# A change to a kernel

A Trainium2 kernel in Tile for eight cores. Each change is traced through the code before it is run; then its result is given, and at the end why.

## The inputs

From the reference program:

~~~python
kernel_name = 'mk_adj_preln_d2_adj_r2_1d5219'
_drawn_inputs = setup_float32
def setup_float32(seed: int=0):
    np.random.seed(seed)
    _w = jnp.asarray
    def _rec_inputs():
        import jax
        import jax.numpy as jnp
        _gk = jax.random.key(0)
        x = -0.0002928 + 1 * jax.random.normal(jax.random.fold_in(_gk, 1), (2048, 256), jnp.float32)
        _a = jax.random.bernoulli(jax.random.fold_in(_gk, 2), 0.0078125, (2048, 2048))
        _a = jnp.logical_or(_a, jnp.swapaxes(_a, -1, -2))
        _a = jnp.logical_or(_a, jnp.eye(2048, dtype=bool))
        _af = _a.astype(jnp.float32)
        _af = _af * jax.random.uniform(jax.random.fold_in(_gk, 3), (2048, 2048), jnp.float32, 0.05, 1000000000.0)
        adj = _af
        return (x, adj)
    x, adj = _rec_inputs()
    def _L0_gnn_setup():
        import jax, jax.numpy as jnp
        import numpy as np
        N_HEADS = 4
        N_HIDDEN = 256
        SLOPE = 0.01
        NEG = -1000000000.0
        key = jax.random.key(0)
        k1, k2, k3, k4 = jax.random.split(key, 4)
        N, F_IN = (4096, 256)
        h = jax.random.normal(k1, (N, F_IN), dtype=jnp.float32)
        W = jax.random.normal(k2, (F_IN, N_HIDDEN * N_HEADS), dtype=jnp.float32) * 0.05
        a = jax.random.normal(k3, (N_HEADS, 2 * N_HIDDEN, 1), dtype=jnp.float32) * 0.05
        adj_mat = jnp.where(jax.random.uniform(k4, (N, N)) < 0.01, 0.0, NEG).astype(jnp.float32)
        return {'h': h, 'adj_mat': adj_mat, 'W': W, 'a': a}
    _L0_gnn_all = _L0_gnn_setup()
    _L0_gnn_in = {k: v for k, v in _L0_gnn_all.items() if k in ('W', 'a')}
    del _L0_gnn_all
    def _L1_gnn_setup():
        import jax, jax.numpy as jnp
        import numpy as np
        N = 4096
        F_IN = 256
        F_OUT = 256
        DENSITY = 0.01
        key = jax.random.key(0)
        k_x, k_adj, k_w, k_b = jax.random.split(key, 4)
        input_features = jax.random.normal(k_x, (N, F_IN), dtype=jnp.float32)
        adj = (jax.random.uniform(k_adj, (N, N)) < DENSITY).astype(jnp.float32)
        idx = jnp.arange(N)
        adj = adj.at[idx, idx].set(1.0)
        W = jax.random.normal(k_w, (F_IN, F_OUT), dtype=jnp.float32) / np.sqrt(F_IN)
        b = jax.random.normal(k_b, (F_OUT,), dtype=jnp.float32) * 0.01
        return {'input_features': input_features, 'adj': adj, 'W': W, 'b': b}
    _L1_gnn_all = _L1_gnn_setup()
    _L1_gnn_in = {k: v for k, v in _L1_gnn_all.items() if k in ('W', 'b')}
    del _L1_gnn_all
    return {'x': x, 'adj': adj, 'L0_gnn_W': _L0_gnn_in['W'], 'L0_gnn_a': _L0_gnn_in['a'], 'L1_gnn_W': _L1_gnn_in['W'], 'L1_gnn_b': _L1_gnn_in['b']}
def setup_float32(seed=0):
    import zlib
    import numpy as np
    out = dict(_drawn_inputs(seed))
    spreads = {}
    factors = {'L1_gnn_b': 6.897}
    for name, (base, spread) in spreads.items():
        noise = np.random.default_rng([zlib.crc32(name.encode()), seed]).standard_normal(out[name].shape)
        drawn = base * np.exp(spread * noise) if base else spread * noise
        out[name] = jnp.asarray(drawn.astype(out[name].dtype))
    for name, factor in factors.items():
        out[name] = (out[name] * factor).astype(out[name].dtype)
    return out
def setup_inputs():
    return {k: jnp.asarray(v).astype(jnp.bfloat16) for k, v in setup_float32(0).items()}
~~~

## The kernel

This version passes the check below.

~~~python
import concourse.bass as bass
import concourse.tile as tile
from concourse import mybir
from concourse.libnrt import PhysicalAddress
from concourse.replica_groups import get_dma_mask_from_physical, logical_to_physical_core_id
BF = mybir.dt.bfloat16
F16 = mybir.dt.float16
F32 = mybir.dt.float32
I32 = mybir.dt.int32
ALU = mybir.AluOpType
ACT = mybir.ActivationFunctionType
AX = mybir.AxisListType
GROUPS = [list(range(8))]
N = 2048
F = 256
H = 4
NT = 16
FO = F + 1
VSQ_SAFE = (43.0 / 16.2) ** 2
KINDS = "ABAAAAABBBAAAABAABCCACACBBCCABBA"
ORDER = {
    "dve": (
        "u0 u3 u4 u14 u7 p3 u15 p0 u11 u6 p11 u12 p4 u10 p15 u5 p10 u17 p5 u9 u1 u16 p6 M0 u2 u8 p12 p2"
        " u22 u13 p16 p13 p18 u24 p22 u20 M2 R u28 u25 X p23 p19 M3 p21 u30 p20 u31 p26 u29 p31 p27 E I p28 M1"
    ),
    "act": "K W0 W1 S1 c18 c19 c21 c23 E c26 c27 I",
    "pe": (
        "a0 H0 H1 V a3 a4 a11 a10 a5 a7 a14 a6 a15 a9 a12 a2 a1 a13 a8 a16"
        " a17 a18 a22 a23 a19 a21 a20 a24 a25 I"
    ),
}
LAST = (26, 31, 30, 27, 29, 28)
SENDS = (3, 4, 6, 7)
def input_shard_spec():
    core = ("core_a", "core_b", "hbm")
    return {"x": (core, None), "adj": (core, None)}
def rank_route(arm, src_rank, dst_rank):
    base = arm.logical - arm.logical % 8
    node = arm.node_id_4
    src = PhysicalAddress.from_phys(logical_to_physical_core_id(base + src_rank, node))
    dst = PhysicalAddress.from_phys(logical_to_physical_core_id(base + dst_rank, node))
    return dst.pnc, dst.rid, get_dma_mask_from_physical(src.phys, dst.phys)
def kernel(tc, ins, outs):
    nc = tc.nc
    x, adj, W, a = ins["x"], ins["adj"], ins["L0_gnn_W"], ins["L0_gnn_a"]
    W1, b1 = ins["L1_gnn_W"], ins["L1_gnn_b"]
    out = outs[0]
    with tc.sbuf_pool(name="sb", bufs=1) as sb, tc.psum_pool(name="ps", bufs=1) as ps, tc.sbuf_pool(
        name="wk", bufs=4
    ) as wk:
        def bank(tag, shape, dt=F32, nm="pw"):
            return ps.tile(shape, dt, tag=tag, name=nm)
        xt = sb.tile([128, 2, F], BF, name="xt")
        nc.sync.dma_start(out=xt[:], in_=x[:, :].rearrange("(p t) f -> p t f", t=2))
        Wt = sb.tile([128, 2, H * F], BF, name="Wt")
        for ft in range(2):
            nc.sync.dma_start(out=Wt[:, ft, :], in_=W[ft * 128 : (ft + 1) * 128, :])
        a16 = sb.tile([16, 128], BF, name="a16")
        nc.sync.dma_start(out=a16[:], in_=a[:, :, :].flatten().rearrange("(r p) -> r p", p=128))
        adjall = sb.tile([128, 2, N], BF, name="adjall")
        adjt = [[adjall[:, t, c * 1024 : (c + 1) * 1024] for c in range(2)] for t in range(2)]
        adjr = adj[:, :].rearrange("(p t) j -> p t j", t=2)
        for t, lo, hi in ((0, 0, 1024), (0, 1024, 2048), (1, 0, 1024), (1, 1024, 1536), (1, 1536, 2048)):
            nc.sync.dma_start(out=adjall[:, t, lo:hi], in_=adjr[:, t, lo:hi])
        W1t = sb.tile([128, 2, F], BF, name="W1t")
        nc.sync.dma_start(out=W1t[:], in_=W1[:, :].rearrange("(t p) f -> p t f", p=128))
        b1t = sb.tile([128, F], BF, name="b1t")
        nc.sync.dma_start(out=b1t[:], in_=b1[:].unsqueeze(0).to_broadcast([128, F]))
        core = nc.sync.partition_id()
        def j_tile(k):
            return 2 * (k % 8) + k // 8
        def adj_block(src, t, jt):
            r = jt // 2
            s = (r % 4) * 256 + jt % 2
            return src[t][r // 4][:, s : s + 255 : 2]
        nc.scalar.preload_act_table_set("natural_log_exp_and_others")
        identt = sb.tile([128, 128], BF, name="identt")
        nc.gpsimd.memset(identt[:], 0.0)
        nc.gpsimd.affine_select(
            out=identt[:], in_=identt[:], compare_op=ALU.not_equal, fill=1.0,
            base=0, pattern=[[-1, 128]], channel_multiplier=1,
        )
        ident = identt[:]
        ones = sb.tile([128, 256], BF, name="ones")
        nc.vector.memset(ones[:], 1.0)
        hone = ones[:, 0:1]
        epst = sb.tile([128, 1], F32, name="epst")
        nc.vector.memset(epst[:], 1e-5)
        mine = sb.tile([128, 2, F], BF, name="mine")
        every2 = [sb.tile([128, 8, F], BF, name=f"res{t}") for t in range(2)]
        for t in range(2):
            nc.gpsimd.memset(every2[t][:], 0.0)
        def warmup(n):
            w_ = bank("y0", [128, 256], nm="warm")
            for _ in range(n):
                nc.tensor.matmul(w_[:], lhsT=ones[:, 0:128], rhs=ones[:], start=True, stop=True)
        def ln_a(s, nm):
            st = wk.tile([128, 6], F32, tag="bnst", name="bnst")
            nc.vector.bn_stats(st[:], s)
            mv = sb.tile([128, 2], F32, name=nm + "mv")
            nc.vector.bn_aggr(mv[:], st[:])
            return mv
        def ln_b(mv, nm):
            lnv = wk.tile([128, 1], F32, tag="lnv", name="lnv")
            nc.scalar.activation(lnv[:], mv[:, 1:2], ACT.Ln, bias=epst[:])
            rstd = sb.tile([128, 1], F32, name=nm + "rstd")
            nc.scalar.activation(rstd[:], lnv[:], ACT.Exp, scale=-0.5)
            return rstd
        def ln_relu_dve(d, s, mv, rstd):
            z = wk.tile([128, F], BF, tag="lnz", name="lnz")
            nc.vector.tensor_scalar(z[:], s, mv[:, 0:1], rstd[:], op0=ALU.subtract, op1=ALU.mult)
            nc.vector.tensor_scalar(d, z[:], 0.0, None, op0=ALU.max)
        def ln_nmr(mv, rstd, nm):
            nmr = sb.tile([128, 1], F32, name=nm + "nmr")
            nc.vector.scalar_tensor_tensor(
                nmr[:], in0=mv[:, 0:1], scalar=-1.0, in1=rstd[:], op0=ALU.mult, op1=ALU.mult
            )
            return nmr
        def ln_relu_act(d, s, rstd, nmr):
            nc.scalar.activation(d, s, ACT.Relu, bias=nmr[:], scale=rstd[:])
        amx = {}
        def amax_half(t, c):
            m = wk.tile([128, 512], BF, tag=f"mx{c}", bufs=2, name="mx")
            nc.vector.tensor_tensor(m[:], adjt[t][c][:, 0:512], adjt[t][c][:, 512:1024], op=ALU.max)
            amx[t, c] = m
        def amax_more(t, lo):
            m = amx[t, 0]
            nc.vector.tensor_tensor(m[:], m[:], adjt[t][1][:, lo : lo + 512], op=ALU.max)
        diag = sb.tile([128, 2, 128], BF, name="diag")
        def amax_comb(t):
            m = amx[t, 0]
            nc.vector.tensor_tensor(m[:], m[:], amx[t, 1][:], op=ALU.max)
        def amax_fold(t, w_):
            m = amx[t, 0]
            nc.vector.tensor_tensor(m[:, 0:w_], m[:, 0:w_], m[:, w_ : 2 * w_], op=ALU.max)
        am = sb.tile([128, 2], F32, name="am")
        def amax_max(t, w_):
            nc.vector.tensor_reduce(
                am[:, t : t + 1], amx[t, 0][:, 0:w_], axis=AX.X, op=ALU.max, negate=True
            )
        def amax_diag(t):
            nc.vector.tensor_scalar(diag[:, t, :], ident, am[:, t : t + 1], 1.0, op0=ALU.mult, op1=ALU.mult)
        def true_max_attention(sl):
            ds = bass.ds
            one = lambda nm, shape, dt=BF: sb.tile(shape, dt, name="tm_" + nm)
            zero = one("zero", [128, 128])
            nc.vector.memset(zero[:], 0.0)
            hTa = AT[:].rearrange("p (k q) i -> p k (q i)", k=2).rearrange("p k (q i) -> p k q i", i=128)
            hr = one("hr", [128, F])
            hTt = one("hTt", [128, 2, 128])
            at = one("at", [128, 16, 128])
            si = one("si", [128, 1], F32)
            hq = one("hq", [128, 2, 128])
            z = one("z", [128, 16, 128], F32)
            mx = one("mx", [128, 1], F32)
            zs = one("zs", [128, 1], F32)
            E = one("E", [128, 16, 128])
            Er = one("Er", [128, 128])
            ET = one("ET", [128, 128])
            hall = one("hall", [128, NT, F])
            adjv = adjall[:].rearrange("i t (r p u) -> i t u r p", r=8, u=2)
            zf = z[:].rearrange("i q p -> i (q p)")
            def init(k):
                nc.tensor.matmul(sl[k], lhsT=zero[:], rhs=zero[:], start=True, stop=False)
            def close(k):
                nc.tensor.matmul(sl[k], lhsT=zero[:], rhs=zero[:], start=False, stop=True)
            def turn(k, src):
                nc.tensor.matmul(sl[k], lhsT=src, rhs=ident, start=True, stop=True)
            for h in range(H):
                for u in range(2):
                    nc.vector.tensor_copy(hall[:, u * 8 : u * 8 + 8, :], every[h][u][:, :, 0:F])
                with tc.For_i(0, NT, 1) as q:
                    nc.vector.tensor_copy(hr[:], hall[:, ds(q, 1), :].rearrange("p o f -> p (o f)"))
                    for ft in range(2):
                        turn(ft, hr[:, ft * 128 : (ft + 1) * 128])
                        nc.vector.tensor_copy(hTa[:, ft, ds(q, 1), :].rearrange("f o p -> f (o p)"), sl[ft])
                with tc.For_i(0, 2, 1) as t:
                    nc.vector.tensor_copy(hr[:], hv[:, ds(t, 1), h, 0:F].rearrange("p o f -> p (o f)"))
                    for ft in range(2):
                        turn(ft, hr[:, ft * 128 : (ft + 1) * 128])
                        nc.vector.tensor_copy(hTt[:, ft], sl[ft])
                    nc.vector.tensor_copy(
                        at[:].rearrange("i (u r) p -> i u r p", u=2),
                        adjv[:, ds(t, 1)].rearrange("i o u r p -> i (o u) r p"),
                    )
                    for k in range(2):
                        nc.tensor.matmul(
                            sl[0][:, 0:1], lhsT=hTt[:, k, :], rhs=aTv[:, h, k, 0:1], start=k == 0, stop=k == 1
                        )
                    nc.vector.tensor_copy(si[:], sl[0][:, 0:1])
                    with tc.For_i(0, NT, 1) as q:
                        nc.vector.tensor_copy(hq[:], hTa[:, :, ds(q, 1), :].rearrange("f k o p -> f k (o p)"))
                        for k in range(2):
                            nc.tensor.matmul(
                                sl[0], lhsT=aTv[:, h, k, 1:2].to_broadcast([128, 128]), rhs=hq[:, k],
                                start=k == 0, stop=k == 1,
                            )
                        nc.vector.tensor_scalar(
                            z[:, ds(q, 1), :].rearrange("i o p -> i (o p)"), sl[0], si[:], None, op0=ALU.add
                        )
                    nc.vector.scalar_tensor_tensor(zf, in0=zf, scalar=0.01, in1=zf, op0=ALU.mult, op1=ALU.max)
                    nc.vector.tensor_tensor(z[:], z[:], at[:], op=ALU.add)
                    nc.vector.tensor_reduce(mx[:], zf, axis=AX.X, op=ALU.max, negate=True)
                    nc.scalar.activation(E[:].rearrange("i q p -> i (q p)"), zf, ACT.Exp, bias=mx[:], accum_out=zs[:])
                    nc.vector.tensor_scalar(zs[:], zs[:], float(H), None, op0=ALU.mult)
                    nc.vector.reciprocal(zs[:], zs[:])
                    init(1)
                    init(2)
                    with tc.For_i(0, NT, 1) as q:
                        nc.vector.tensor_copy(Er[:], E[:, ds(q, 1), :].rearrange("i o p -> i (o p)"))
                        nc.vector.tensor_copy(hr[:], hall[:, ds(q, 1), :].rearrange("p o f -> p (o f)"))
                        turn(0, Er[:])
                        nc.vector.tensor_copy(ET[:], sl[0])
                        for k in range(2):
                            nc.tensor.matmul(
                                sl[1 + k], lhsT=ET[:], rhs=hr[:, k * 128 : (k + 1) * 128], start=False, stop=False
                            )
                    for k in range(2):
                        close(1 + k)
                        acc_ = x1[:, ds(t, 1), k * 128 : (k + 1) * 128].rearrange("i o f -> i (o f)")
                        nc.vector.scalar_tensor_tensor(
                            acc_, in0=sl[1 + k], scalar=zs[:], in1=acc_, op0=ALU.mult, op1=ALU.add
                        )
        sched = tc.manual_schedule(
            engines={
                mybir.EngineType.PE, mybir.EngineType.Activation, mybir.EngineType.DVE, mybir.EngineType.Pool
            }
        )
        sched.__enter__()
        warmup(14)
        mv0 = ln_a(xt[:, 0, :], "l00")
        rs0 = ln_b(mv0, "l00")
        mv1 = ln_a(xt[:, 1, :], "l01")
        rs1 = ln_b(mv1, "l01")
        z0 = [wk.tile([128, F], BF, tag="lnz", name="lnz") for t in range(2)]
        for t, (mv, rs) in enumerate(((mv0, rs0), (mv1, rs1))):
            nc.vector.tensor_scalar(z0[t][:], xt[:, t, :], mv[:, 0:1], rs[:], op0=ALU.subtract, op1=ALU.mult)
        for t in range(2):
            nc.vector.tensor_scalar(mine[:, t, :], z0[t][:], 0.0, None, op0=ALU.max)
        WT = [sb.tile([128, 8, 128], BF, name=f"WT{ft}") for ft in range(2)]
        hT = sb.tile([128, 2, F], BF, name="hT")
        pT = bank("x0", [128, 2, F], BF)
        def w_trans(ft, half, eng_copy, tag):
            p = bank(tag, [128, 4, 128], BF)
            for c in range(4):
                lo = (half * 4 + c) * 128
                nc.tensor.transpose(p[:, c, :], Wt[:, ft, lo : lo + 128], ident)
            eng_copy(WT[ft][:, half * 4 : half * 4 + 4, :], p[:])
        w_trans(0, 0, nc.scalar.copy, "x1")
        aT = sb.tile([128, 16], BF, name="aT")
        pa = bank("y1", [128, 16], BF)
        nc.tensor.transpose(pa[:], a16[:], ident[0:16, 0:16])
        nc.vector.tensor_copy(aT[:], pa[:])
        aTv = aT[:].rearrange("p (h s t) -> p h t s", h=H, s=2, t=2)
        w_trans(0, 1, nc.vector.tensor_copy, "x2")
        w_trans(1, 0, nc.scalar.copy, "x3")
        for t in range(2):
            for dt in range(2):
                nc.tensor.transpose(
                    pT[:, dt, t * 128 : (t + 1) * 128], mine[:, t, dt * 128 : (dt + 1) * 128], ident
                )
        amax_half(0, 0)
        w_trans(1, 1, nc.scalar.copy, "y2")
        nc.scalar.copy(hT[:], pT[:])
        GT = sb.tile([128, NT, 2, 128], BF, name="GT")
        AT = sb.tile([128, NT, F], BF, name="AT")
        pG = {}
        def g_trans(t, q, tag):
            p = bank(tag, [128, 4, 128], nm="pG")
            pG[t, q] = p
            for k in range(4):
                nc.tensor.matmul(
                    p[:, k, :], lhsT=adj_block(adjt, t, j_tile(q * 4 + k)), rhs=ident, start=k == 0, stop=False
                )
        def g_max(t, q):
            nc.tensor.matmul(
                pG[t, q][:], lhsT=ones[:, 0:128], rhs=diag[:, t : t + 1, :].to_broadcast([128, 4, 128]),
                start=False, stop=True,
            )
        def g_exp(t, q):
            nc.scalar.activation(GT[:, q * 4 : q * 4 + 4, t, :], pG[t, q][:], ACT.Exp)
        pv = bank("y3", [128, 2, 2 * H])
        def vmm(ft, heads):
            for h in heads:
                for dt in range(2):
                    nc.tensor.matmul(
                        pv[:, ft, h * 2 : h * 2 + 2], lhsT=WT[ft][:, h * 2 + dt, :], rhs=aTv[:, h, dt, :],
                        start=dt == 0, stop=dt == 1,
                    )
        amax_half(0, 1)
        amax_comb(0)
        g_trans(0, 2, "y1")
        vmm(0, range(H))
        vmm(1, (0, 1))
        g_trans(0, 3, "x1")
        vmm(1, (2, 3))
        V = sb.tile([128, 2, H, 2], BF, name="V")
        nc.scalar.copy(V[:].rearrange("p t h s -> p t (h s)"), pv[:])
        ssq = sb.tile([128, 1], BF, name="ssq")
        vsq = wk.tile([128, 16], F32, tag="vsq", name="vsq")
        with nc.allow_low_precision(reason="compared with a bound that has slack"):
            nc.scalar.activation(vsq[:], pv[:].rearrange("p t c -> p (t c)"), ACT.Square, accum_out=ssq[:])
        gate = sb.tile([128, 2], F32, name="gate")
        flag = sb.tile([1, 1], I32, name="flag")
        g_trans(0, 0, "x2")
        pdq = bank("x3", [128, 2 * H + 1])
        pd = pdq[:, 0 : 2 * H].rearrange("p (t h) -> p t h", t=2)
        pq = pdq[:, 2 * H : 2 * H + 1]
        for t in range(2):
            for ft in range(2):
                nc.tensor.matmul(
                    pd[:, t, :], lhsT=hT[:, ft, t * 128 : (t + 1) * 128], rhs=V[:, ft, :, 1],
                    start=ft == 0, stop=ft == 1,
                )
        hW = {}
        def h_w(t, hp, tag):
            p = hW[t, hp] = bank(tag, [128, 2, F], nm="hW")
            for ft in range(2):
                nc.tensor.matmul(
                    p[:], lhsT=hT[:, ft, t * 128 : (t + 1) * 128], rhs=Wt[:, ft, hp * 2 * F : (hp + 1) * 2 * F],
                    start=ft == 0, stop=ft == 1,
                )
        nc.tensor.matmul(pq, lhsT=ones[:, 0:128], rhs=ssq[:], start=True, stop=True)
        amax_half(1, 0)
        amax_fold(0, 256)
        nc.vector.tensor_scalar(gate[:, 0:1], pq, VSQ_SAFE, None, op0=ALU.is_le)
        nc.vector.tensor_scalar(gate[:, 1:2], pq, VSQ_SAFE, -0.99, op0=ALU.is_le, op1=ALU.mult)
        nc.vector.tensor_scalar(flag[:], gate[0:1, 0:1], 0.5, None, op0=ALU.is_lt)
        amax_fold(0, 128)
        amax_more(1, 0)
        amax_max(0, 128)
        dmine = sb.tile([128, 2, H], F32, name="dmine")
        amax_more(1, 512)
        amax_diag(0)
        amax_max(1, 512)
        amax_diag(1)
        nc.scalar.copy(dmine[:], pd)
        vmine = sb.tile([128, 2, H], F32, name="vmine")
        nc.scalar.activation(vmine[:], pd, ACT.Exp, scale=gate[:, 0:1])
        dall = sb.tile([128, 8, 8], F32, name="dall")
        hv = sb.tile([128, 2, H, FO], BF, name="hv")
        every = [[sb.tile([128, 8, FO], BF, name=f"ev{h}{t}") for t in range(2)] for h in range(H)]
        cch = tc.collective(
            replica_groups=GROUPS, shared_outs=[dall[:]] + [e[:] for eh in every for e in eh], sems=9, stream="gh"
        )
        cc = cch.__enter__()
        arrivals, waited = [], []
        def arrived():
            for sem, inc, dst in arrivals[len(waited) :]:
                waited.append(dst)
                cc.wait_inc(sem, inc, acquire=[dst])
        def share(dst, src):
            k = len(arrivals)
            inc = cc.remote_dma_broadcast_einops(dst, src, remote_sem=cc.sems[k], repeat="R p f -> S p R f")
            arrivals.append((cc.sems[k], inc, dst))
            if k == 0:
                arrived()
        def share_h(h, t):
            if h < 2:
                nc.scalar.activation(hv[:, t, h, 0:F], hW[t, 0][:, h, :], ACT.Copy, scale=vmine[:, t, h : h + 1])
            else:
                nc.gpsimd.tensor_scalar(
                    hv[:, t, h, 0:F], hw2[t][:, h - 2, :], vmine[:, t, h : h + 1], 1.0, op0=ALU.mult, op1=ALU.mult
                )
            share(every[h][t][:], hv[:, t, h, :])
        share(dall[:], dmine[:].rearrange("p t h -> p (t h)"))
        h_w(0, 0, "x0")
        hw2 = [sb.tile([128, 2, F], BF, name=f"hw2{t}") for t in range(2)]
        huge = sb.tile([128, 1], F32, name="huge")
        nc.gpsimd.tensor_scalar(huge[:], gate[:, 0:1], -1e30, 1e30, op0=ALU.mult, op1=ALU.add)
        nc.gpsimd.tensor_scalar(
            hv[:, :, :, F : F + 1], vmine[:].unsqueeze(3), float(H), huge[:], op0=ALU.mult, op1=ALU.add
        )
        share_h(0, 0)
        C = sb.tile([128, H, F], BF, name="C")
        S99 = sb.tile([128, H, F], F32, name="S99")
        pS = []
        def s_rows(hp):
            p = bank(("y2", "y1")[hp], [128, 2, F])
            pS.append(p)
            for h2 in range(2):
                for ft in range(2):
                    h = hp * 2 + h2
                    nc.tensor.matmul(
                        p[:, h2, :], lhsT=V[:, ft, h, 0:1].to_broadcast([128, 128]), rhs=hT[:, ft, :],
                        start=ft == 0, stop=ft == 1,
                    )
        s_rows(0)
        h_w(1, 0, "y0")
        g_trans(0, 1, "x3")
        g_max(0, 0)
        g_trans(1, 0, "y2")
        r = sb.tile([128, NT, H], F32, name="r")
        nd = sb.tile([128, NT, H], F32, name="nd")
        dv = dall[:].rearrange("p r (t h) -> p (r t) h", t=2)
        nc.scalar.activation(C[:, 0:2, :], pS[0][:], ACT.Exp, scale=gate[:, 1:2])
        share_h(1, 0)
        nc.scalar.activation(r[:], dv, ACT.Exp, scale=gate[:, 1:2])
        nc.gpsimd.tensor_scalar(nd[:], dv, gate[:, 1:2], 1.0, op0=ALU.mult, op1=ALU.mult)
        share_h(0, 1)
        Us, Ps = {}, {}
        def u_dve(i):
            h0, jt = i // 16 * 2, j_tile(i % 16)
            U = wk.tile([128, 2, F], BF, tag="U", bufs=8, name="U")
            for h in range(2):
                nc.vector.tensor_scalar(
                    U[:, h, :], C[:, h0 + h, :], r[:, jt, h0 + h : h0 + h + 1], 1.0, op0=ALU.mult, op1=ALU.max
                )
            Us[i] = U
        def u_act(i):
            h0, jt = i // 16 * 2, j_tile(i % 16)
            U = wk.tile([128, 2, F], BF, tag="UA", bufs=3, name="UA")
            for h in range(2):
                nc.scalar.activation(
                    U[:, h, :], S99[:, h0 + h, :], ACT.Relu, bias=nd[:, jt, h0 + h : h0 + h + 1]
                )
            nc.scalar.activation(U[:], U[:], ACT.Exp)
            Us[i] = U
        def product(i, eng):
            P = wk.tile([128, 2, F], BF, tag="P", bufs=32, name="P")
            g = GT[:, i % 16 : i % 16 + 1].rearrange("p k t i -> p k (t i)")
            eng.tensor_tensor(P[:], Us[i][:], g.to_broadcast([128, 2, F]), op=ALU.mult)
            Ps[i] = P
        pending = [(2, 0), (3, 0), (2, 1), (3, 1)]
        O = {}
        uses = [i for tok in ORDER["pe"].split() for i in [int(tok[1:] or -1)] if tok[0] == "a"] + list(LAST)
        def attend(i, h2, t):
            h, k = i // 16 * 2 + h2, i % 16
            nc.tensor.matmul(
                O[h, t][:, 0:FO], lhsT=Ps[i][:, h2, t * 128 : (t + 1) * 128], rhs=every[h][k // 8][:, k % 8, :],
                start=i in (uses[0], uses[16]), stop=i in (uses[15], uses[31]),
            )
        A = [[sb.tile([128, N // 2], BF, name=f"A{t}{c}") for c in range(2)] for t in range(2)]
        acc = sb.tile([128, 2, N // 2], BF, name="acc")
        def row_acc(t):
            nc.gpsimd.tensor_tensor(acc[:, t], A[t][0][:], A[t][1][:], op=ALU.add)
        x1 = sb.tile([128, 2, F], F32, name="x1")
        h1 = [sb.tile([128, F], BF, name=f"h1{t}") for t in range(2)]
        every1 = [sb.tile([128, 8, F], BF, name=f"ev1{t}") for t in range(2)]
        rz = sb.tile([128, 2, H], F32, name="rz")
        Y = sb.tile([128, 2, F], F32, name="Y")
        def recip(t, h):
            nc.vector.reciprocal(rz[:, t, h : h + 1], O[h, t][:, F:FO])
        def add_head(t, h):
            nc.vector.scalar_tensor_tensor(
                x1[:, t, :], in0=O[h, t][:, 0:F], scalar=rz[:, t, h : h + 1], in1=x1[:, t, :], op0=ALU.mult, op1=ALU.add
            )
        mvs = {}
        def layer_norm(t, between=lambda: None):
            st = wk.tile([128, 6], F32, tag="bnst", name="bnst")
            nc.vector.bn_stats(st[:], x1[:, t, :])
            between()
            mv = sb.tile([128, 2], F32, name=f"l1{t}mv")
            nc.vector.bn_aggr(mv[:], st[:])
            mvs[t] = mv
        zps = [sb.tile([128, F], BF, name=f"zp{t}") for t in range(2)]
        def layer_sub(t):
            nc.vector.tensor_scalar(zps[t][:], x1[:, t, :], mvs[t][:, 0:1], 0.0, op0=ALU.subtract, op1=ALU.max)
        def layer_rstd(t):
            return ln_b(mvs[t], f"l1{t}")
        def layer_out(cc, t, rs):
            if t:
                nc.vector.tensor_scalar(h1[t][:], zps[t][:], rs[:], None, op0=ALU.mult)
            else:
                nc.scalar.activation(h1[t][:], zps[t][:], ACT.Copy, scale=rs[:])
            return cc.remote_dma_broadcast_einops(
                every1[t][:], h1[t][:], remote_sem=cc.sems[t], repeat="R p f -> S p R f"
            )
        pc = []
        def colcnt(half):
            for jp in range(half * 4, half * 4 + 4):
                for k in range(2):
                    for t in range(2):
                        nc.tensor.matmul(
                            pc[0][:, jp, k, t : t + 1], lhsT=adj_block(A, t, jp * 2 + k), rhs=hone,
                            start=True, stop=True,
                        )
        pA = {}
        def a_trans(jp, tag):
            p = pA[jp] = bank(tag, [128, 2, 2, 128], BF)
            for k in range(2):
                for t in range(2):
                    nc.tensor.transpose(p[:, k, t, :], adj_block(A, t, jp * 2 + k), ident)
        def a_copy(jp, act):
            p = pA[jp]
            dst = AT[:, jp * 2 : jp * 2 + 2, :]
            if act:
                nc.scalar.copy(dst, p[:].rearrange("p k t i -> p k (t i)"))
            else:
                nc.vector.tensor_copy(dst, p[:].rearrange("p k t i -> p k (t i)"))
        g_max(1, 0)
        g_max(0, 1)
        g_trans(1, 1, "y3")
        g_max(1, 1)
        g_max(0, 2)
        g_trans(1, 2, "x0")
        g_max(1, 2)
        g_max(0, 3)
        g_trans(1, 3, "y0")
        g_max(1, 3)
        g_exp(0, 0)
        g_exp(1, 0)
        share_h(1, 1)
        for q in range(1, 4):
            for t in range(2):
                g_exp(t, q)
        def attends(i):
            for h2 in range(2):
                for t in range(2):
                    attend(i, h2, t)
        def begin(ph):
            arrived()
            if ph:
                cch.__exit__(None, None, None)
            for k, tag in enumerate((("x2", "x3", "y2", "y3"), ("y1", "x1", "x0", "y0"))[ph]):
                O[k // 2 + 2 * ph, k % 2] = bank(tag, [128, 512], nm="O")
        done, counts = set(), {"c": 0, "q": 0, "b": 0}
        def ready(eng, tok):
            kind, i = tok[0], int(tok[1:] or -1)
            if kind == "p":
                return ("u" if KINDS[i] == "A" else "c") + tok[1:] in done
            if kind == "c":
                return counts["c"] - counts["q"] < 3
            if kind == "b" and counts["b"] + 1 in SENDS and f"W{pending[0][1]}" not in done:
                return False
            if kind == "b":
                return "u" + tok[1:] in done
            if kind == "a":
                return ("b" if KINDS[i] == "B" else "p") + tok[1:] in done and (i < 16 or not pending)
            if kind == "R":
                return all(f"a{k}" in done for k in range(16))
            if kind == "E":
                return ("X" if eng == "dve" else "R") in done
            if kind == "K":
                return "V" in done
            if kind == "W":
                return f"H{i}" in done
            if kind == "S":
                return i == 0 or "K" in done
            if kind == "u" and i >= 16:
                return "K" in done
            if kind == "X":
                return "Eact" in done
            if kind == "r":
                return f"M{2 * i}" in done and f"M{2 * i + 1}" in done
            return True
        def emit(eng, tok):
            kind, i = tok[0], int(tok[1:] or -1)
            if kind == "u":
                u_dve(i)
            elif kind == "c":
                u_act(i)
                counts["c"] += 1
            elif kind == "p":
                product(i, nc.vector)
                counts["q"] += KINDS[i] == "C"
            elif kind == "b":
                product(i, nc.gpsimd)
                counts["b"] += 1
                if counts["b"] in SENDS:
                    share_h(*pending.pop(0))
            elif kind == "M":
                t, c = i // 2, i % 2
                nc.vector.tensor_scalar(A[t][c][:], adjt[t][c], 0.0, None, op0=ALU.not_equal)
            elif kind == "S":
                hs = slice(2 * i, 2 * i + 2)
                nc.scalar.activation(S99[:, hs], C[:, hs], ACT.Ln)
            elif kind == "a":
                if i in (uses[0], uses[16]):
                    begin(i // 16)
                attends(i)
            elif kind == "R":
                for h in (1, 0):
                    for t in range(2):
                        recip(t, h)
            elif kind == "E" and eng == "act":
                for t in range(2):
                    nc.scalar.activation(Y[:, t, :], O[1, t][:, 0:F], ACT.Copy, scale=rz[:, t, 1:2])
            elif kind == "E":
                for t in range(2):
                    add_head(t, 0)
            elif kind == "X":
                nc.gpsimd.tensor_tensor(x1[:], Y[:], xt[:], op=ALU.add)
            elif kind == "H":
                h_w(i, 1, ("x0", "x1")[i])
            elif kind == "V":
                s_rows(1)
            elif kind == "K":
                nc.scalar.activation(C[:, 2:4, :], pS[1][:], ACT.Exp, scale=gate[:, 1:2])
            elif kind == "W":
                nc.scalar.copy(hw2[i][:], hW[i, 1][:])
            elif kind == "r":
                row_acc(i)
            done.add(tok + eng if kind == "E" else tok)
        queues = {eng: order.split() for eng, order in ORDER.items()}
        queues["pool"] = []
        for tok in queues["dve"]:
            if tok[0] == "u" and KINDS[int(tok[1:])] == "B":
                queues["pool"].append("b" + tok[1:])
            if tok in "XI":
                queues["pool"].append(tok)
        queues["dve"].remove("X")
        queues["pool"] += ["r0", "r1"]
        while any(queues.values()):
            moved = False
            if all(q and q[0] == "I" for q in queues.values()) and "Edve" in done:
                arrived()
                unsafe = nc.values_load(
                    flag[:],
                    skip_runtime_bounds_check_because="a comparison wrote it",
                )
                slots = [bank(tag, [128, 128], nm="slot") for tag in ("x2", "x3", "y2", "y3")]
                with tc.If(unsafe > 0):
                    true_max_attention([slot[:] for slot in slots])
                for q in queues.values():
                    q.pop(0)
                moved = True
            for eng in ("pe", "pool", "act", "dve"):
                q = queues[eng]
                if q and q[0] != "I" and ready(eng, q[0]):
                    emit(eng, q.pop(0))
                    moved = True
            assert moved, queues
        cnts = sb.tile([128, 8, 2], F32, name="cnts")
        cntr = sb.tile([128, 8, 2], F32, name="cntr")
        rows = sb.tile([128, 2], F32, name="rows")
        Zb = {(t, half): sb.tile([128, 2, 128], BF, name=f"Zb{t}{half}") for t in range(2) for half in range(2)}
        for z_ in Zb.values():
            nc.gpsimd.memset(z_[:], 0.0)
        with tc.collective(
            replica_groups=GROUPS, shared_outs=[every1[0][:], every1[1][:], cntr[:]], sems=3, stream="g1"
        ) as cc:
            def last(t, heads, lo, hi):
                for h in heads:
                    for i in LAST[lo:hi]:
                        attend(i, h - 2, t)
            last(0, (3,), 0, 6)
            last(0, (2,), 0, 6)
            recip(0, 3)
            add_head(0, 3)
            recip(0, 2)
            add_head(0, 2)
            layer_norm(0)
            layer_sub(0)
            rs = layer_rstd(0)
            inc0 = layer_out(cc, 0, rs)
            last(1, (3,), 0, 6)
            last(1, (2,), 0, 6)
            recip(1, 3)
            add_head(1, 3)
            pc.append(bank("x2", [128, 8, 2, 2], nm="pc"))
            colcnt(0)
            a_trans(0, "x3")
            a_copy(0, True)
            recip(1, 2)
            add_head(1, 2)
            layer_norm(1)
            a_trans(1, "y2")
            a_copy(1, True)
            colcnt(1)
            layer_sub(1)
            rs = layer_rstd(1)
            inc1 = layer_out(cc, 1, rs)
            nc.vector.tensor_reduce(cnts[:], pc[0][:], axis=AX.X, op=ALU.add)
            incc = cc.remote_dma_broadcast_einops(
                cntr[:], cnts[:], remote_sem=cc.sems[2], rearrange="R p S f -> S p R f"
            )
            for jp, tag in ((2, "y3"), (3, "y1"), (4, "x0"), (5, "x2"), (6, "x3"), (7, "y0")):
                a_trans(jp, tag)
            for jp in range(2, 8):
                a_copy(jp, jp % 2 == 0)
            for t, inc in ((0, inc0), (1, inc1)):
                cc.wait_inc(cc.sems[t], inc, acquire=[every1[t][:]])
            cc.wait_inc(cc.sems[2], incc, acquire=[cntr[:]])
        deg = sb.tile([128, 2], F32, name="deg")
        rdeg = sb.tile([128, 2], F32, name="rdeg")
        for w_ in (512, 256, 128):
            if w_ == 256:
                nc.vector.tensor_reduce(deg[:], cntr[:].rearrange("p r t -> p t r"), axis=AX.X, op=ALU.add)
            if w_ == 128:
                nc.vector.reciprocal(rdeg[:], deg[:])
            nc.vector.tensor_tensor(acc[:, :, 0:w_], acc[:, :, 0:w_], acc[:, :, w_ : 2 * w_], op=ALU.add)
        nc.vector.tensor_reduce(rows[:], acc[:, :, 0:128], axis=AX.X, op=ALU.add)
        chunks = [(t, half) for t in range(2) for half in range(2)]
        c0, c1, d0, d1 = chunks
        Z = {}
        def z_bank(c, ft, tag):
            Z[c, ft] = bank(tag, [128, 64], nm="Z")
        def z_part(tj, c, ft, rs=range(8)):
            lo = c[0] * 128 + c[1] * 64
            for r in rs:
                nc.tensor.matmul(
                    Z[c, ft][:], lhsT=every1[tj][:, r, ft * 128 : (ft + 1) * 128],
                    rhs=AT[:, 2 * r + tj, lo : lo + 64],
                    start=tj == 0 and r == 0, stop=tj == 1 and r == 7,
                )
        for (c, ft), tag in zip(
            [(c, ft) for c in chunks for ft in range(2)], ("x1", "y1", "x0", "x2", "x3", "y0", "y2")
        ):
            z_bank(c, ft, tag)
        for rs in (range(6), range(6, 8)):
            for c, ft in Z:
                z_part(0, c, ft, rs)
        ratio = sb.tile([128, 2], F32, name="ratio")
        nc.vector.tensor_tensor(ratio[:], rows[:], rdeg[:], op=ALU.mult)
        def x1b(t):
            nc.vector.scalar_tensor_tensor(
                x1[:, t, :], in0=b1t[:], scalar=ratio[:, t : t + 1], in1=x1[:, t, :], op0=ALU.mult, op1=ALU.add
            )
        x1b(0)
        with tc.collective(replica_groups=GROUPS, shared_outs=[e[:] for e in every2], sems=4, stream="g2") as cc:
            def z_copy(c, ft):
                t, half = c
                nc.scalar.copy(Zb[c][:, ft, half * 64 : half * 64 + 64], Z[c, ft][:])
            def z_out(c, tag):
                t, half = c
                rows_ = slice(half * 64, half * 64 + 64)
                pz = bank(tag, [128, F], nm="pz")
                for ft in range(2):
                    nc.tensor.matmul(pz[:], lhsT=Zb[c][:, ft, :], rhs=W1t[:, ft, :], start=ft == 0, stop=ft == 1)
                nc.vector.scalar_tensor_tensor(
                    every2[t][rows_, 0, :], in0=pz[rows_, :], scalar=rdeg[rows_, t : t + 1], in1=x1[rows_, t, :],
                    op0=ALU.mult, op1=ALU.add,
                )
            def z_last(c, fts=(0, 1)):
                for ft in fts:
                    z_part(1, c, ft)
                    z_copy(c, ft)
            z_last(c0)
            z_last(c1)
            z_out(c0, "y3")
            x1b(1)
            z_last(d0)
            z_out(c1, "x1")
            z_bank(d1, 1, "y1")
            z_part(0, d1, 1)
            z_last(d1, (0,))
            z_out(d0, "x0")
            z_last(d1, (1,))
            z_out(d1, "x2")
            for arm in tc.SwitchCoreId([mybir.EngineType.Pool], n=128):
                rank = arm.logical % 8
                if rank:
                    pid, rid, mask = rank_route(arm, rank, 0)
                    for k, (t, half) in enumerate(chunks):
                        rows_ = slice(half * 64, half * 64 + 64)
                        cc.remote_dma(
                            every2[t][rows_, rank, :], every2[t][rows_, 0, :], remote_sem=cc.sems[k],
                            pid=pid, routing_id=rid, dma_engine_mask=mask,
                        )
                else:
                    cc.wait_entry_barrier(synchronizes=[])
                    total = sum(bin(rank_route(arm, r, 0)[2]).count("1") for r in range(1, 8))
                    for k, (t, half) in enumerate(chunks):
                        cc.wait_inc(cc.sems[k], total, acquire=[every2[t][half * 64 : half * 64 + 64]])
        sched.__exit__(None, None, None)
        outr = out[:, :].rearrange("(r p t) f -> p r t f", r=8, t=2)
        with tc.If(core == 0):
            for t, half in chunks:
                rows_ = slice(half * 64, half * 64 + 64)
                nc.sync.dma_start(out=outr[rows_, :, t, :], in_=every2[t][rows_])
~~~

## The check

Each version is built for the chip and then run in the instruction-level simulator with its race detector on. The run must end, and the outputs must be finite and agree with the reference within bounds. A version can fail by a data race, a semaphore race, a deadlock, NaN or inf, wrong values, a read of memory that it has not written, or a refusal by the build. The simulator fills memory that was never written with NaN and refuses most reads of bytes that still belong to an earlier tile. Tile gives a tile its slot at its first write; tiles of one tag take their slots in the order in which the code first writes them, while other ready work may be reordered; a deadlock over slots is found when the kernel is built. The race detector takes semaphore waits and drains, with what follows from them, as order. Queue order serves between TensorE's matmuls and transposes, except in the row-tile case below; on another engine it does not order a compute instruction's write after an earlier compute instruction's read, whatever the distance. It also counts as data races, when nothing orders them, two engines on one PSUM bank and 32-partition quadrant, reads included; two matmuls from different row tiles of one tiling mode into one bank and quadrant; and two Pool instructions in which different Q7 cores both read or both write the same 16 partitions, the cores being counted from each operand's start partition. A wait on an engine's compute instruction covers its earlier compute instructions. Most reads of SBUF or PSUM bytes last written under another tensor's name are refused, padding included.

## Change 1, to the kernel above

~~~diff
--- before.py
+++ after.py
@@ -17,19 +17,19 @@
 NT = 16
 FO = F + 1
 VSQ_SAFE = (43.0 / 16.2) ** 2
-KINDS = "ABAAAAABBBAAAABAABCCACACBBCCABBA"
+KINDS = "AAAABAAAAABAABACBCCAABACBAAABCAA"
 ORDER = {
     "dve": (
-        "u0 u3 u4 u14 u7 p3 u15 p0 u11 u6 p11 u12 p4 u10 p15 u5 p10 u17 p5 u9 u1 u16 p6 M0 u2 u8 p12 p2"
-        " u22 u13 p16 p13 p18 u24 p22 u20 M2 R u28 u25 X p23 p19 M3 p21 u30 p20 u31 p26 u29 p31 p27 E I p28 M1"
+        "M0 u1 u2 u0 u6 u4 p2 u5 M1 p0 p1 u11 p5 p11 u14 u8 u7 p14 u13 p8 p6 u19 p15 u16 p7 u10 u12 u3"
+        " u9 p3 p9 u28 u27 p12 u30 u21 u24 R u31 p27 X p18 u22 p23 p17 p19 u20 p22 p20 p31 u25 p29 E I u26 p30 M3 p26 p25 M2"
     ),
-    "act": "K W0 W1 S1 c18 c19 c21 c23 E c26 c27 I",
+    "act": "K W0 W1 S0 c15 S1 c17 c18 c23 c29 E I",
     "pe": (
-        "a0 H0 H1 V a3 a4 a11 a10 a5 a7 a14 a6 a15 a9 a12 a2 a1 a13 a8 a16"
-        " a17 a18 a22 a23 a19 a21 a20 a24 a25 I"
+        "V H0 H1 a0 a1 a2 a4 a5 a11 a6 a8 a13 a7 a14 a15 a3 a9 a10 a12 a16"
+        " a18 a21 a17 a19 a22 a20 a23 I a24 a27"
     ),
 }
-LAST = (26, 31, 30, 27, 29, 28)
+LAST = (28, 31, 29, 30, 26, 25)
 SENDS = (3, 4, 6, 7)
 def input_shard_spec():
     core = ("core_a", "core_b", "hbm")
@@ -147,6 +147,8 @@
             nc.vector.memset(zero[:], 0.0)
             hTa = AT[:].rearrange("p (k q) i -> p k (q i)", k=2).rearrange("p k (q i) -> p k q i", i=128)
             hr = one("hr", [128, F])
+            vh = one("vh", [128, 4])
+            own = one("own", [128, 2, F])
             hTt = one("hTt", [128, 2, 128])
             at = one("at", [128, 16, 128])
             si = one("si", [128, 1], F32)
@@ -166,16 +168,20 @@
                 nc.tensor.matmul(sl[k], lhsT=zero[:], rhs=zero[:], start=False, stop=True)
             def turn(k, src):
                 nc.tensor.matmul(sl[k], lhsT=src, rhs=ident, start=True, stop=True)
-            for h in range(H):
-                for u in range(2):
-                    nc.vector.tensor_copy(hall[:, u * 8 : u * 8 + 8, :], every[h][u][:, :, 0:F])
+            with tc.For_i(0, H, 1) as h:
+                nc.vector.tensor_copy(
+                    hall[:].rearrange("p (u r) f -> p u r f", u=2),
+                    evt[:, ds(h, 1), :, :, 0:F].rearrange("p o u r f -> p (o u) r f"),
+                )
+                nc.vector.tensor_copy(vh[:], aT[:, ds(h * 4, 4)])
+                nc.vector.tensor_copy(own[:], hv[:, :, ds(h, 1), 0:F].rearrange("p t o f -> p t (o f)"))
                 with tc.For_i(0, NT, 1) as q:
                     nc.vector.tensor_copy(hr[:], hall[:, ds(q, 1), :].rearrange("p o f -> p (o f)"))
                     for ft in range(2):
                         turn(ft, hr[:, ft * 128 : (ft + 1) * 128])
                         nc.vector.tensor_copy(hTa[:, ft, ds(q, 1), :].rearrange("f o p -> f (o p)"), sl[ft])
                 with tc.For_i(0, 2, 1) as t:
-                    nc.vector.tensor_copy(hr[:], hv[:, ds(t, 1), h, 0:F].rearrange("p o f -> p (o f)"))
+                    nc.vector.tensor_copy(hr[:], own[:, ds(t, 1), :].rearrange("p o f -> p (o f)"))
                     for ft in range(2):
                         turn(ft, hr[:, ft * 128 : (ft + 1) * 128])
                         nc.vector.tensor_copy(hTt[:, ft], sl[ft])
@@ -185,14 +191,14 @@
                     )
                     for k in range(2):
                         nc.tensor.matmul(
-                            sl[0][:, 0:1], lhsT=hTt[:, k, :], rhs=aTv[:, h, k, 0:1], start=k == 0, stop=k == 1
+                            sl[0][:, 0:1], lhsT=hTt[:, k, :], rhs=vh[:, k : k + 1], start=k == 0, stop=k == 1
                         )
                     nc.vector.tensor_copy(si[:], sl[0][:, 0:1])
                     with tc.For_i(0, NT, 1) as q:
                         nc.vector.tensor_copy(hq[:], hTa[:, :, ds(q, 1), :].rearrange("f k o p -> f k (o p)"))
                         for k in range(2):
                             nc.tensor.matmul(
-                                sl[0], lhsT=aTv[:, h, k, 1:2].to_broadcast([128, 128]), rhs=hq[:, k],
+                                sl[0], lhsT=vh[:, 2 + k : 3 + k].to_broadcast([128, 128]), rhs=hq[:, k],
                                 start=k == 0, stop=k == 1,
                             )
                         nc.vector.tensor_scalar(
@@ -339,9 +345,10 @@
         nc.scalar.activation(vmine[:], pd, ACT.Exp, scale=gate[:, 0:1])
         dall = sb.tile([128, 8, 8], F32, name="dall")
         hv = sb.tile([128, 2, H, FO], BF, name="hv")
-        every = [[sb.tile([128, 8, FO], BF, name=f"ev{h}{t}") for t in range(2)] for h in range(H)]
+        evt = sb.tile([128, H, 2, 8, FO], BF, name="evt")
+        every = [[evt[:, h, t] for t in range(2)] for h in range(H)]
         cch = tc.collective(
-            replica_groups=GROUPS, shared_outs=[dall[:]] + [e[:] for eh in every for e in eh], sems=9, stream="gh"
+            replica_groups=GROUPS, shared_outs=[dall[:]] + [e for eh in every for e in eh], sems=9, stream="gh"
         )
         cc = cch.__enter__()
         arrivals, waited = [], []
@@ -362,7 +369,7 @@
                 nc.gpsimd.tensor_scalar(
                     hv[:, t, h, 0:F], hw2[t][:, h - 2, :], vmine[:, t, h : h + 1], 1.0, op0=ALU.mult, op1=ALU.mult
                 )
-            share(every[h][t][:], hv[:, t, h, :])
+            share(every[h][t], hv[:, t, h, :])
         share(dall[:], dmine[:].rearrange("p t h -> p (t h)"))
         h_w(0, 0, "x0")
         hw2 = [sb.tile([128, 2, F], BF, name=f"hw2{t}") for t in range(2)]
~~~

### Trace

**Step 1. Hunks in order.**
(a) `KINDS`, `ORDER`, `LAST`: new engine assignment and queue order. They touch tags U (8 slots), UA (3), P (32), the PSUM tags of O, hW and pS, `S99[:, 0:2]`, and the points of the sends.
(b) New SBUF tiles `vh` [128,4] and `own` [128,2,256].
(c) `for h in range(H)` becomes `tc.For_i(0, H, 1)`, with copies from `evt`, `aT` and `hv` at dynamic h.
(d) `hr` is read from `own`.
(e) Two matmul operands move from `aTv` to `vh`.
(f) `evt` [128,4,2,8,257] replaces eight tiles; `every` becomes views and `shared_outs` takes them.
(g) `share` receives the view without `[:]`.

**Step 2. Are the token sets complete?** KINDS by index: B = 4, 10, 13, 16, 21, 24, 28; C = 15, 17, 18, 23, 29; the rest are A.
- Twelve A's below 16 (0–3, 5–9, 11, 12, 14) each have a u and a p. A's above are 19, 20, 22, 25, 26, 27, 30, 31, also with both.
- All five c tokens and p15, p17, p18, p23, p29 are present.
- PE has sixteen a's below 16, ten above (16–24, 27), and LAST gives 25, 26, 28–31: sixteen.
- `uses[0]`=0, `uses[15]`=12, `uses[16]`=16, `uses[31]`=25, so `start` and `stop` fall on the first and last matmul of each O.

**Step 3. Does every send happen?** The pool queue follows the u order: b4 b13 b16 b10 b28 b21 b24 X I r0 r1. There are seven b's. `SENDS = (3, 4, 6, 7)` fires at b16, b10, b21 and b24 and empties `pending` exactly. W0 and W1 are emitted in the second and third rounds, before b16. The condition `not pending` for a16 can therefore be met.

**Step 4. The emission loop by hand.** Round 1: V, K, M0. Round 2: H0, W0, u1. Round 3: H1, W1, u2. Then S0/u0, c15/u6, S1/u4, then b4/c17/p2, c18/u5. c23 is held, since 3−0 is not below 3. M1, p0, then a0 calls `begin(0)` with the five early shares outstanding; `dall` was already waited for.
- Middle: u19 and u16 need K, which is done. p15 makes q=1, so c23 goes. u24 and b24 come before R; R needs a0..a15, whose last needs are p12 and b10.
- End: p18 makes q=2 and c29 goes (4−2=2). E on ACT follows, then X on Pool, then p29 and DVE's E. X was removed from the DVE queue, so p18 does not sit behind it.
- All four queues then show I. Afterwards a24, a27, u26, p30, M3, p26, p25, M2, r0, r1 drain; r0 has M0 and M1. `assert moved` holds throughout.

**Step 5. Can tag U deadlock?** Live tiles, with Pool counted as never freeing: five after u4, eight after u9, six after p9 (4, 13, 19, 16, 10, 12), eight after u27, seven after p12, eight after u30. u21 therefore waits on one of b4, b13, b16, b10, and u24 on another. Those need only u4, u13, u16 and u10, all earlier on DVE, and Pool's remote waits in `begin(0)` cover sends already issued.
Would strict rotation bite? u30, the nineteenth... recount: 1, 2, 0, 6, 4, 5, 11, 14, 8, 7, 13, 19, 16, 10, 12, 3, 9, 28, 27, 30 makes it the twentieth, on u19's place, and p19 comes later. The old order had u8 seventeenth on u12's place with p12 after it; that version built, so slots come from a free pool. With a free pool no cycle exists.

**Step 6. Tag UA.** c15, c17, c18 fill three slots. c23 takes the one p15 frees. c29 follows p18 in emission and needs any one freed by p18, p23 or p17. On DVE these wait only for c18, c23 and c17, never c29. P has 32 slots for 32 products.

**Step 7. PSUM tags after moving V, H0, H1 ahead of a0.** V takes y1, last `g_trans(0, 2)`, read by `g_exp(0, 2)`; H0 takes x0 after `g_exp(1, 2)`; H1 takes x1 after `g_exp(0, 3)`. All those exps stand on ACT before K, so K→V→g_exp is not circular. `begin(0)` takes x2, x3, y2, y3, whose readers are also earlier. `begin(1)` takes y1, x1, x0, y0 after K, W1, W0 and the exps. a24 and a27 now follow the If block; its slots use x2, x3, y2, y3, so open O groups of heads 2 and 3 keep their banks. By the Trainium skill's PSUM page a `first_mm` clears only its own bank, so those sums survive.

**Step 8. c15 on heads 0 and 1.** Does `S99[:, 0:2]` exist? S0 writes Ln of `C[:, 0:2]`, filled before the loop, and stands before c15. `exp(relu(ln C + nd))` equals `max(C*r, 1)`, with `nd` from the same `dv` and gate. S1 precedes c17. Values agree.

**Step 9. `evt` views.** Each `evt[:, h, t]` is 8·257 bf16 = 4112 contiguous bytes per partition, disjoint from the others. `attend` indexes `[:, k % 8, :]`, giving [128,257] as before. Sends for heads 2 and 3 arrive while PE reads heads 0 and 1, but in other bytes. The heads 2–3 waits, `acquire=[dst]`, sit in `begin(1)` before a16. Were tracking coarser, these waits would only also follow a0..a15, already earlier on PE. How `shared_outs` treats several views of one tile is not printed; `wait_inc` already accepts partial views in `every2`.

**Step 10. The dynamic h loop.** The `evt` slice is [128,1,2,8,256]; `(o u)` merges a size-1 dim; `hall` gets row u·8+r, as before. `aT` columns are h·4+s·2+t, so `vh[:, k]` is s=0 and `vh[:, 2+k]` is s=1, matching `aTv`. For h=3, `ds(12, 4)` ends at 16, in bounds. `own` is written before the t loop reads it; all operands are SBUF bf16 from partition 0. Loops are now three deep, costing registers; no limit is printed. On these inputs the branch is unlikely to run: the sum of V² is about 2048·0.04² ≈ 3.3, below 7.04.

**Step 11. Space.** `evt` is 32896 bytes, slightly less than eight padded tiles; `own` and `vh` add about 1 KiB. A rough sum of about 196 KiB stands against the 208 KiB of the SBUF page, so it fits.

**Step 12. Forecast.** No fault was found. The riskiest new access is PE's read of `evt` while other slices receive remote data; the disjoint `evt[:, h, t]` views with `cc.wait_inc(sem, inc, acquire=[dst])` close it. What remains open is the builder's handling of views in `shared_outs` and of the deeper loop. The version should pass.

Verdict before the run: it passes the check (chance of passing: 82 in 100).

### Result

The version passed the check.

## Why change 1 passed

A near version read memory that it had not written, or went out of bounds:

~~~text
concourse.bass_interp.WorkerFailure: Worker process crashed during simulation: 2 (exit code 1), 4 (exit code 1), 5 (exit code 1), 7 (exit code 1)
Worker 2 raised RuntimeError: Attempt to read data for sbuf tensor S99_303 (id: 53) accessed memory that's uninitialized
(The other workers' errors are in this exception's `raised`, and on stderr.)
~~~

From that version to this one:

~~~diff
--- before.py
+++ after.py
@@ -18,17 +18,17 @@
 FO = F + 1
 VSQ_SAFE = (43.0 / 16.2) ** 2
-KINDS = "AAAAAAABBABABAACBCCAAACAACAABABA"
+KINDS = "AAAABAAAAABAABACBCCAABACBAAABCAA"
 ORDER = {
     "dve": (
-        "u4 u0 u2 u1 p2 u7 u11 p0 p4 u5 u9 u12 p5 p1 M2 u13 p9 p11 u3 u24 p3 u29 p15 u10 u14 u8 p13 u6"
-        " p14 u19 u16 p6 u30 u28 p24 u21 M1 R M3 u23 p19 p21 u20 p22 p20 X p18 p17 p23 u31 u27 p25 E I p27 p29 u26 p31 p26 M0"
+        "M0 u1 u2 u0 u6 u4 p2 u5 M1 p0 p1 u11 p5 p11 u14 u8 u7 p14 u13 p8 p6 u19 p15 u16 p7 u10 u12 u3"
+        " u9 p3 p9 u28 u27 p12 u30 u21 u24 R u31 p27 X p18 u22 p23 p17 p19 u20 p22 p20 p31 u25 p29 E I u26 p30 M3 p26 p25 M2"
     ),
-    "act": "K W0 W1 S1 c15 S0 c17 c18 c22 c25 E I",
+    "act": "K W0 W1 S0 c15 S1 c17 c18 c23 c29 E I",
     "pe": (
-        "a0 V H0 H1 a2 a1 a4 a5 a7 a9 a3 a11 a12 a15 a10 a13 a14 a6 a8 a16"
-        " a19 a21 a22 a18 a17 a20 a23 I a24 a25"
+        "V H0 H1 a0 a1 a2 a4 a5 a11 a6 a8 a13 a7 a14 a15 a3 a9 a10 a12 a16"
+        " a18 a21 a17 a19 a22 a20 a23 I a24 a27"
     ),
 }
-LAST = (30, 28, 27, 29, 31, 26)
+LAST = (28, 31, 29, 30, 26, 25)
 SENDS = (3, 4, 6, 7)
 def input_shard_spec():
~~~

The passing order could most easily have broken at the new token `c15`. For i = 15, `u_act` computes `h0 = 15 // 16 * 2 = 0` and reads `S99[:, 0:2]`, which only token `S0` writes: `nc.scalar.activation(S99[:, hs], C[:, hs], ACT.Ln)`.

Nothing in `ready` ties them. For a `c` token it tests only `counts["c"] - counts["q"] < 3`. The text order of the `act` string alone decides.

Here it is `K W0 W1 S0 c15 S1 c17`, so columns 0:2 are written before `c15`, and `S1` writes 2:4 before `c17`. Tile then tracks the write before the read.

The near version had `S1 c15 S0` with a C also at index 15. `c15` was issued while only half 2:4 had been written, and the run stopped with "sbuf tensor S99_303 ... accessed memory that's uninitialized". The message names the tensor, not the instruction, but only `u_act` reads `S99`, and the other `c` tokens (17, 18, 22, 25) read 2:4 after `S1` wrote it; that leaves `c15` as the reader.

The original kernel had no C below 16, so `S1` alone sufficed. The deciding rule comes from the code's token order and the check's refusal of unwritten reads.

On a chip. No chip run of this version is shown, and a pass in the simulator leaves that open.

The trace in hindsight. The forecast was right. Step 8 decided it: it asked whether `S99[:, 0:2]` exists for `c15` and closed it with `S0` "stands before c15", the order that the near version lacked.

Step 4 is false in one count: "the five early shares outstanding" is four, (0,0), (1,0), (0,1), (1,1), with `dall` already waited for.

Step 5 is also wrong to speak of "Pool's remote waits in `begin(0)`": `cc.wait_inc` as called there only declares the count and holds no engine, so Pool does not wait there; later accesses to the acquired buffers, such as the `attend` matmuls, do. Its conclusion on tag U stands without that clause. Step 5's free pool was inferred from the earlier build, and step 11's 196 KiB is an unlisted sum. Step 9 left the views in `shared_outs` open and step 10 the three-deep loop; the pass settles that both build. By step 10's estimate of 3.3 against 7.04 the body of `true_max_attention` was likely not run, so this result does not show its new indexing to be right.

To carry over. When an order string moves work items to another engine's form, check for each moved item which half of each shared table it reads and that the writer's token stands earlier, because the readiness test here covers only the count of open `c` tokens.
